# A change to a kernel

A Trainium2 kernel in raw Bass. Each change is traced through the code before it is run; then its result is given, and at the end why.

## The inputs

The reference program's inputs, by name, type and shape:

~~~text
x: float32 [1, 256, 256]
ctx_1024: float32 [1, 4096, 256]
mask_Bx1xS2_bk0: bool [1, 1, 4096]
mask_Bx1xSxS2_bf1: bool [1, 1, 256, 4096]
L0_xattn_W_out: float32 [256, 256]
L0_xattn_scale: float32 []
L0_xattn_log_C: float32 []
L0_attn_w_qkv: float32 [768, 256]
L0_attn_b_qkv: float32 [768]
L0_attn_qn_w: float32 [16]
L0_attn_kn_w: float32 [16]
L0_attn_w_proj: float32 [256, 256]
L0_attn_b_proj: float32 [256]
L0_ffn_weight: float32 [256, 256]
L1_xattn_Wq: float32 [256, 256]
L1_xattn_bq: float32 [256]
L1_xattn_Wk: float32 [256, 256]
L1_xattn_bk: float32 [256]
L1_xattn_Wv: float32 [256, 256]
L1_xattn_bv: float32 [256]
L1_xattn_Wo: float32 [256, 256]
L1_xattn_bo: float32 [256]
L1_attn_Wq: float32 [16, 64, 256]
L1_attn_bq: float32 [16, 64]
L1_attn_Wk: float32 [16, 64, 256]
L1_attn_bk: float32 [16, 64]
L1_attn_Wv: float32 [16, 64, 256]
L1_attn_bv: float32 [16, 64]
L1_attn_proj: float32 [1024, 256]
L1_ffn_g1: float32 [256]
L1_ffn_g2: float32 [256]
L1_ffn_Wq: float32 [256, 256]
L1_ffn_Wkc: float32 [64, 256]
L1_ffn_Wvc: float32 [64, 256]
L1_ffn_Wo: float32 [256, 256]
L1_ffn_Wr: float32 [8, 256]
L1_ffn_expert_bias: float32 [8]
L1_ffn_sW1: float32 [256, 256]
L1_ffn_sW2: float32 [256, 256]
L1_ffn_sW3: float32 [256, 256]
L1_ffn_eW1: float32 [8, 256, 256]
L1_ffn_eW2: float32 [8, 256, 256]
L1_ffn_eW3: float32 [8, 256, 256]
~~~

## The kernel

This version passes the check below. Parts that the changes do not touch are left out, as marked.

~~~python
from contextlib import ExitStack
import numpy as np
import concourse.bass as bass
from concourse import mybir
F32 = mybir.dt.float32
BF16 = mybir.dt.bfloat16
I32 = mybir.dt.int32
U8 = mybir.dt.uint8
ALU = mybir.AluOpType
ACT = mybir.ActivationFunctionType
AX = mybir.AxisListType
P = 128
S = 256
D = 256
S2 = 4096
H = 16
DH = D // H
QT = S // P
KT = D // P
NCH = S2 // P
UNIT_CH = NCH // 2
UNIT_KEYS = UNIT_CH * P
GROUP_CH = 4
GROUPS = UNIT_CH // GROUP_CH
PARTS = 3
MAXROW = 96
LOROW = MAXROW + PARTS
STACK = LOROW + DH
STACK0 = MAXROW + DH
KSPLIT = 1024
SPLITS = S2 // KSPLIT
CBLK = 512
E_T = 8
E_DH = 64
# ... lines 35 to 38 left out
RSQRT_MAGIC = float(0x5F3759DF)
RSQRT_POLY = (0.27406409802012394, (-0.9034915739820695, 1.7067952240054962), (-4.242021545393216, 5.265408709688565))
class Kern:
    def __init__(self, nc, ctx, ins, out):
        self.nc, self.ctx, self.i, self.out = nc, ctx, ins, out
        self.sems = {}
        self.dve_ordered = [0]
        self.pool_ordered = [0]
        self.small_pairs = 0
    def sb(self, name, shape, dt=F32):
        t = self.ctx.enter_context(self.nc.sbuf_tensor("sb_" + name, shape, dt))
        return t
    def sem(self, name):
        if name not in self.sems:
            self.sems[name] = self.ctx.enter_context(self.nc.semaphore(name))
        return self.sems[name]
class Order:
    def __init__(self, eng, sem, count):
        self.eng, self.sem, self.count = eng, sem, count
    def link(self, *several):
        for ins in several:
            self.count[0] += 1
            ins.then_inc(self.sem, 1)
        self.eng.wait_ge(self.sem, self.count[0])
def allocate(k):
    nc = k.nc
    k.kd0 = nc.dram_tensor("k_parts_l0", [8, P // DH, PARTS, DH, KSPLIT], BF16, kind="Internal").ap()
    k.kd1 = nc.dram_tensor("k_parts_l1", [H, PARTS * DH, S2], BF16, kind="Internal").ap()
    k.qd = nc.dram_tensor("q_parts", [2, PARTS, D, S], BF16, kind="Internal").ap()
    k.ps = k.ctx.enter_context(nc.psum_tensor("ps", [P, 8, 512], F32))
    k.x = k.sb("x", [P, QT, D])
    k.ident = k.sb("ident", [P, P])
    k.ident_bf = k.sb("ident_bf", [P, P], BF16)
    k.quad_sum = k.sb("quad_sum", [P, 32])
    k.ones_row = k.sb("ones_row", [1, CBLK])
    k.ln_stats = k.sb("ln_stats", [P, QT, 6])
    k.ln_mv = k.sb("ln_mv", [P, QT, 2])
    k.rs_v = k.sb("rs_v", [P, 64])
    k.rs_y = k.sb("rs_y", [P, 64])
    k.rs_t = k.sb("rs_t", [P, 64])
    k.rs_z = k.sb("rs_z", [P, 64])
    k.rs_w = k.sb("rs_w", [P, 64])
    k.ctx_two = k.sb("ctx_two", [P, KT, CBLK])
    k.xn = k.ctx_two[:, 0, :].rearrange("p (t d) -> p t d", t=QT)
    k.xnT = k.ctx_two[:, 1, :].rearrange("p (t q) -> p t q", t=KT)
    k.o_nat = k.sb("o_nat", [P, QT, D])
    k.oT = k.sb("oT", [P, KT, S])
    k.q_f = k.sb("q_f", [P, KT, S])
    k.q_r = k.sb("q_r", [P, KT, S])
    k.q_p = k.sb("q_p", [P, PARTS, KT, S], BF16)
    k.q_all = k.sb("q_all", [P, H, S], BF16)
    k.q_st = k.sb("q_st", [P, 2, S], BF16)
    k.k_st = k.sb("k_st", [P, 4, UNIT_KEYS], BF16)
    k.v_st = k.sb("v_st", [P, 2, NCH, 32])
    k.v_rows = k.sb("v_rows", [P, NCH, D])
    k.v_proj = k.sb("v_proj", [P, NCH, D])
    k.probs = k.sb("probs", [P, 2, UNIT_KEYS // P, S])
    k.acc_sb = k.sb("acc_sb", [P, 2, S])
    k.rec = k.sb("rec", [P, 2, QT])
    k.keep = k.sb("keep", [P, NCH])
    k.keep_u8 = k.sb("keep_u8", [P, NCH], U8)
    k.l0_scale = k.sb("l0_scale", [P, 1])
    k.x_two = k.sb("x_two", [P, QT, 2 * DH])
    k.l0_logc = k.sb("l0_logc", [P, 1])
    k.cap = k.sb("cap", [P, 1])
    k.neg_cap = k.sb("neg_cap", [P, 1])
    k.b1_k = k.sb("b1_k", [P, KT])
    k.b1_v = k.sb("b1_v", [P, D])
    k.w1_q = k.sb("w1_q", [P, KT, D])
    k.w1_o = k.sb("w1_o", [P, KT, D])
    k.b1_qo = k.sb("b1_qo", [P, 2, D])
    k.any_keep = k.sb("any_keep", [P, QT])
    k.mask_sum = k.sb("mask_sum", [P, QT])
    k.masked_f = k.sb("masked_f", [P, 1])
    k.masked_i = k.sb("masked_i", [1, 1], I32)
    k.m_blk = k.sb("m_blk", [P, 2, QT, S2 // 1024])
    k.m_neg = k.sb("m_neg", [P, 2, QT])
    k.m_res = k.sb("m_res", [P, 2, QT])
    k.m_parts = k.sb("m_parts", [P, 2, QT, PARTS], BF16)
    k.q_m = k.sb("q_m", [P, 2, S], BF16)
# ... lines 119 to 125 stand in the diff
    at = [0]
    def carve(n):
        at[0] += n
        return k.early[:, at[0] - n:at[0]]
    k.w_out0, k.wk1, k.wv1, k.w_ffn0 = [carve(KT * D).rearrange("p (t n) -> p t n", t=KT) for _ in range(4)]
    k.w_qkv0 = carve(KT * 3 * D).rearrange("p (t n) -> p t n", t=KT)
    k.w_proj0 = carve(H // 4 * D)[:, 0:KT * D].rearrange("p (t n) -> p t n", t=KT)
    k.ctx_blk = carve(KT * CBLK).rearrange("p (t n) -> p t n", t=KT)
    k.kd_r = carve(2 * CBLK).rearrange("p (t n) -> p t n", t=2)
    k.kd_bf = carve(PARTS * CBLK).bitcast(BF16).rearrange("p (b s n) -> p b s n", b=2, s=PARTS)
    k.b_qkv0, k.b_proj0 = k.bias_rows[:, 0:3 * D], k.bias_rows[:, 3 * D:4 * D]
    k.e_w = k.early[:, 0:6144].rearrange("p (s t n) -> p s t n", s=3, t=KT)
    k.e_proj = k.early[:, 6144:8192].rearrange("p (t n) -> p t n", t=E_T)
    k.e_bv = k.bias_rows[:, :]
    k.e_bqk = k.sb("e_bqk", [P, 2, E_T])
    k.causal = k.sb("causal", [P, P], BF16)
    k.f_comb = k.sb("f_comb", [P, QT, N_EXP + 1])
    k.f_lg = k.sb("f_lg", [P, QT, N_EXP])
    k.f_rw = k.sb("f_rw", [P, QT, N_EXP])
    k.f_gt = k.sb("f_gt", [P, QT, N_EXP, N_EXP])
    k.f_eq = k.sb("f_eq", [P, QT, N_EXP, N_EXP])
    k.f_low = k.sb("f_low", [P, N_EXP, N_EXP])
    k.f_rank = k.sb("f_rank", [P, QT, N_EXP])
    k.f_sel = k.sb("f_sel", [P, 2, QT, N_EXP])
    k.f_pick = k.sb("f_pick", [P, 2, QT, N_EXP])
    k.f_p = k.sb("f_p", [P, 2, QT])
    k.f_w = k.sb("f_w", [P, 4, QT])
    k.four_mask = k.sb("four_mask", [P, 4])
    k.ones_sq = k.sb("ones_sq", [P, P])
    k.w_qkn = k.sb("w_qkn", [P, 2, DH])
    k.nmax = k.sb("nmax", [P, 2 * H])
    k.sums = k.sb("sums", [P, 2 * H])
    k.inv = k.sb("inv", [P, 2 * H])
    k.w_tern = k.sb("w_tern", [P, KT, D], BF16)
    k.w_sum = k.sb("w_sum", [P, 1])
    k.w_scale = k.sb("w_scale", [P, 1])
    k.w_inv = k.sb("w_inv", [P, 1])
    k.a_scale = k.sb("a_scale", [P, QT])
    k.a_inv = k.sb("a_inv", [P, QT])
    k.a_q = k.sb("a_q", [P, QT, D], BF16)
    k.a_qT = k.sb("a_qT", [P, KT, S], BF16)
    flat = lambda t, dims: t.rearrange(f"p {dims} -> p ({dims})")
    pf = flat(k.probs[:, :, :, :], "b c q")
    k.qk_w = pf[:, 0:1024].rearrange("p (t n) -> p t n", t=QT)
    k.q_four = pf[:, 1024:3072].rearrange("p (e c q) -> p e c q", e=4, c=KT)
    k.o_raw = flat(k.q_p[:, :, :, :], "s t q").bitcast(F32)[:, 0:QT * H * (DH + 1)].rearrange("p (t h c) -> p t h c", t=QT, h=H)
    k.ones_bf = k.q_p.rearrange("p s t q -> p (s t q)")[MAXROW:LOROW, 0:1024]
    k.qk = pf[:, 4096:5120].rearrange("p (t n) -> p t n", t=QT)
    k.qk_sq = pf[:, 5120:6144].rearrange("p (t n) -> p t n", t=QT)
    k.kT_self = pf[:, 6144:6656].rearrange("p (t n) -> p t n", t=KT)
    k.v_self = pf[:, 6656:7680].rearrange("p (t h n) -> p t h n", t=KT, h=H)
    qa = flat(k.q_all[:, :, :], "h q").bitcast(F32)
    k.sp_rows = qa[:, 0:1024].rearrange("p (b e n) -> p b e n", b=2, e=2)
    k.sp_T = qa[:, 1024:2048].rearrange("p (b n) -> p b n", b=2)
    k.e_qT = pf[:, 0:2048].rearrange("p (t q) -> p t q", t=E_T)
    k.e_kT = k.k_st[:, :, :].rearrange("p s n -> p (s n)").bitcast(F32)[:, 0:E_T * S].rearrange("p (t q) -> p t q", q=S)
    k.e_v = pf[:, 4096:6144].rearrange("p (t n) -> p t n", t=KT)
    k.e_oT = pf[:, 6144:8192].rearrange("p (h i c) -> p h i c", h=2 * E_T, c=E_T)
    k.x_ffn = k.o_nat
    k.f_qT = pf[:, 0:512].rearrange("p (t q) -> p t q", t=KT)
    k.f_v = pf[:, 768:896].rearrange("p (t n) -> p t n", t=KT)
    k.f_tanh = pf[:, 1024:2048].rearrange("p (b n) -> p b n", b=2)
    k.f_gate = pf[:, 2048:3072].rearrange("p (b n) -> p b n", b=2)
    k.f_hT = pf[:, 3072:4096].rearrange("p (b t q) -> p b t q", b=2, t=KT)
    fs = vf[:, 6144:8192]
    k.f_wq = fs[:, 0:512].rearrange("p (t n) -> p t n", t=KT)
    k.f_wo = fs[:, 512:1024].rearrange("p (t n) -> p t n", t=KT)
    k.f_wkc = fs[:, 1024:1280].rearrange("p (t n) -> p t n", t=KT)
    k.f_wvc = fs[:, 1280:1408].rearrange("p (t n) -> p t n", t=KT)
    k.f_wr = fs[:, 1408:1424].rearrange("p (t n) -> p t n", t=KT)
    k.f_g = fs[:, 1424:1428].rearrange("p (s t) -> p s t", s=2)
    k.f_be = fs[:, 1428:1436]
    vp = k.v_proj[:, :, :].rearrange("p c d -> p (c d)")
    place = [vp[:, n * 512:(n + 1) * 512] for n in range(16)] + [vf[:, n * 512:(n + 1) * 512] for n in range(11)]
    k.f_exp = [[place[3 * e + w].rearrange("p (t n) -> p t n", t=KT) for w in range(3)] for e in range(N_EXP + 1)]
    k.v_pairs = vf.rearrange("p (g c n) -> p g c n", g=H // 2, c=NCH)
    rows0 = vp[:, 0:2048].bitcast(BF16)
    k.q_rows = rows0[:, 0:QT * (H - 2) * STACK0].rearrange("p (h c) -> p h c", c=STACK0)
    k.q_two = rows0[:, QT * (H - 2) * STACK0:QT * H * STACK0].rearrange("p (h c) -> p h c", c=STACK0)
    k.x_rest = flat(k.q_f[:, :, :], "t q")[:, 0:QT * (D - 2 * DH)].rearrange("p (t n) -> p t n", t=QT)
# ... lines 206 to 251 left out
def load_q_stack(k, sp, layer):
    stored, loaded = k.sem("q_stored"), k.sem("q_loaded")
    sp.wait_ge(stored, 16 * PARTS)
    rows = [(r * DH, r // 2) for r in range(2 * PARTS)] + [(LOROW, 0)]
    for row, p in rows:
        sp.dma_start(k.q_all[row:row + DH, :, :],
                     k.qd[layer, p].rearrange("(h d) q -> d h q", d=DH)).then_inc(loaded, 16)
    assert len(rows) == Q_LOADS
def load_k_unit(k, sp, kd, h, half, slot, loaded):
    ks = slice(half * UNIT_KEYS, (half + 1) * UNIT_KEYS)
    for r in range(PARTS):
        sp.dma_start(k.k_st[2 * DH * r:2 * DH * (r + 1), slot, :], kd[h, 0:2 * DH, ks]).then_inc(loaded, 16)
    sp.dma_start(k.k_st[LOROW:STACK, slot, :], kd[h, 2 * DH:3 * DH, ks]).then_inc(loaded, 16)
# ... lines 265 to 285 left out
def load_block(k, eng, n, blk):
    eng.dma_start(blk[:, n % 3], k.i["ctxT_blocks"][n]).then_inc(k.sem(f"ctxT_in{n % 3}"), 16)
# ... lines 288 to 293 left out
def first_unit(k, h, half):
    if h < 4:
        s = 4 * half + h % 2
        return k.kd0[h // 2, s:s + 3:2]
    return k.kd0[2:4, 4 * half + h - 4]
def late_unit(k, h, half):
    return k.kd0[FIRST_LATE + 2 * half:FIRST_LATE + 2 * half + 2, h - 8]
def load_k0_unit(k, sp, unit, slot, loaded):
    rows = unit.rearrange("b s d n -> (s d) b n")
    dst = k.k_st[:, slot, :].rearrange("p (b n) -> p b n", n=KSPLIT)
    for r in range(PARTS):
        sp.dma_start(dst[2 * DH * r:2 * DH * (r + 1)], rows[0:2 * DH]).then_inc(loaded, 16)
    sp.dma_start(dst[MAXROW:STACK0], rows[2 * DH:3 * DH]).then_inc(loaded, 16)
def split_rows0(k, link, src, dst, done):
# ... lines 308 to 316 left out
    v.tensor_copy(dst[:, :, MAXROW:STACK0], one(0))
    v.tensor_copy(pair(2), twice).then_inc(done, 1)
def stage_cross0(k):
# ... lines 320 to 325 left out
    k_in = [k.sem(f"a_k_in{j}") for j in range(4)]
# ... lines 327 to 330 left out
    blk = late[:, PARTS * KSPLIT:2 * PARTS * KSPLIT].rearrange("p (b n) -> p b n", n=KSPLIT)
# ... lines 332 to 335 left out
    def first_slot(eng, fold, row, part):
        eng.dma_start(k.k_st[row:row + DH, 0, fold * KSPLIT:(fold + 1) * KSPLIT],
# ... lines 338 to 345 left out
    with nc.Block() as block:
        @block.sync
        def _(sp):
            ctx_blocks = i["ctxT"].rearrange("(t p) n -> p t n", p=P)
            def load_first(it, j):
                load_k0_unit(k, sp, first_unit(k, 2 * it + j // 2, j % 2), j, k_in[j])
            def load_late(it, j):
                load_k0_unit(k, sp, late_unit(k, 2 * it + j // 2, j % 2), j, k_in[j])
# ... lines 354 to 357 left out
            def store_kd1(it, j):
                sp.wait_ge(s["kd_split"], 2 * it + j + 1)
                for p in (1, 2, 0):
                    sp.dma_start(k.kd1[8 * j:8 * j + 8, p * DH:(p + 1) * DH, bass.ds(sp.snap(it * CBLK), CBLK)],
# ... lines 362 to 381 left out
            load_block(k, sp, 0, blk)
# ... lines 383 to 388 left out
            for fold in range(2):
                first_slot(sp, fold, MAXROW, 2)
# ... lines 391 to 394 left out
            load_block(k, sp, 1, blk)
# ... lines 396 to 402 left out
            load_block(k, sp, 2, blk)
            store_block(1)
            next_pair(1)
            load_block(k, sp, 3, blk)
# ... lines 407 to 412 left out
            load_block(k, sp, 4, blk)
# ... lines 414 to 421 left out
            load_block(k, sp, 5, blk)
            for n in (2, 3):
                sp.wait_ge(k.sem(f"k0_stored{n % 2}"), blocks_stored(n))
            for j in range(4):
# ... lines 426 to 432 left out
                if j < 2:
                    load_block(k, sp, 6 + j, blk)
# ... lines 435 to 454 left out
        def _(pool):
# ... lines 456 to 470 left out
            def stage(it, b):
# ... lines 472 to 477 left out
                g.tensor_copy(k.q_st[0:STACK0, b, :], k.q_all[0:STACK0, h, :]).then_inc(s["staged"], 1)
# ... lines 479 to 484 left out
        def _(act):
# ... lines 486 to 494 left out
            a.activation(parts[:, 0, 0], blk[:, 0], ACT.Copy).then_inc(s["first_hi"], 1)
# ... lines 496 to 498 left out
            a.activation(parts[:, 0, 1], blk[:, 0], ACT.Copy).then_inc(s["first_mid"], 1)
# ... lines 500 to 506 left out
            a.activation(k.q_st[0:STACK0, :, :].rearrange("p b q -> p (b q)"), turned(1)[:, 0:2 * S], ACT.Copy).then_inc(s["q_first"], 1)
# ... lines 508 to 524 left out
        def _(pe):
# ... lines 526 to 538 left out
            def qk(it, j, g, first):
# ... lines 540 to 545 left out
                elif g == 0:
                    pe.wait_ge(k_in[j], 16 * K_LOADS * (it if j == 0 else it + 1))
# ... lines 548 to 552 left out
                for c in range(GROUP_CH):
                    n = GROUP_CH * g + c
                    last = t.matmul(out[:, c, :], k.k_st[0:STACK0, j, n * P:(n + 1) * P], k.q_st[0:STACK0, j // 2, :],
# ... lines 556 to 607 left out
            def body(it, first, fresh=False):
                for j in range(4):
                    pit, pj = (it - 1, 3) if j == 0 else (it, j - 1)
                    for g, cs in enumerate([[], [0, 1], [2], [3]]):
                        qk(it, j, g, first)
                        for c in cs:
                            if not (first and j == 0):
                                pv(pit, pj, c, fresh if j == 0 else first)
# ... lines 616 to 622 left out
                    if not first:
                        project(it, j, False, fresh)
# ... lines 625 to 652 left out
        def _(dve):
# ... lines 654 to 703 left out
            def split_block(n):
                x, out = blk[:, n % 3], parts[:, n % 2]
# ... lines 706 to 715 left out
            def turned_to_stack(n):
                h0 = 2 if n == 0 else 4 * n
                dve.wait_ge(s["q_turned"], n + 2)
                v.tensor_copy(k.q_all[0:STACK0, h0:4 * n + 4, :].rearrange("p h q -> p (h q)"),
# ... lines 720 to 723 left out
            v.tensor_tensor(blk[:, 0], blk[:, 0], parts[:, 0, 0], ALU.subtract).then_inc(s["first_res"], 1)
# ... lines 725 to 727 left out
            scaled_rows(k.x_two, slice(0, 2 * DH))
            dve.wait_ge(s["first_mid"], 1)
            v.tensor_tensor(parts[:, 0, 2], blk[:, 0], parts[:, 0, 1], ALU.subtract).then_inc(k.sem("k0_split"), 1)
# ... lines 731 to 736 left out
            scaled_rows(k.x_rest, slice(2 * DH, D))
# ... lines 738 to 906 left out
def stage_self0(k):
    nc = k.nc
    vec, sc, t = nc.vector, nc.scalar, nc.tensor
    quad = lambda h: slice(32 * (h // 2 % 4), 32 * (h // 2 % 4) + 32)
    half = lambda h: slice(64 * (h // 4 % 2), 64 * (h // 4 % 2) + 64)
    att = Small(k, [((h, h + 4), q) for h0 in (0, 2, 8, 10) for q in range(QT) for h in (h0, h0 + 1)], False,
                q_of=lambda h, q: k.q_four[half(h), h % 4, h // 8, q * P:(q + 1) * P],
                k_of=lambda h, nk: k.kT_self[half(h), h // 8, 0:nk],
# ... lines 915 to 918 left out
    with nc.Block() as block:
        @block.sync
        def _(sp):
            sp.dma_start(k.mask_u8, k.i["mask_Bx1xSxS2_bf1"].rearrange("a b (t p) n -> p (a b t) n", p=P)).then_inc(k.sem("d_mask_in"), 16)
            for h in range(2):
                for piece in range(3):
                    load_k1_piece(k, sp, h, h, piece, k.sem(f"d_k_in{h}{piece}"))
            sp.dma_start(k.k_st[MAXROW:LOROW, :, :].rearrange("p s (a b) -> p (s a) b", b=1024),
# ... lines 927 to 988 left out
                sc.activation(k.q_four[:, e].rearrange("p c q -> p (c q)"), k.ps[:, 0, :], ACT.Copy, scale=k.four_mask[:, e:e + 1]).then_inc(k.sem("b_qkT_in"), 1)
            small_act(k, act, att)
        @block.vector
        def _(dve):
            link = Order(dve, k.sem("dve_order"), k.dve_ordered).link
            dve.wait_ge(k.sem("a_oT_ps"), 2)
            vec.tensor_copy(k.oT[:, 1, :], k.ps[:, 0, 0:S]).then_inc(k.sem("a_oT"), 1)
            dve.wait_ge(k.sem("a_y"), 1)
            link(vec.tensor_tensor(k.x[:, :, :], k.x[:, :, :], k.ps[:, 6:8, 0:D], ALU.add))
            layer_norm(k, dve, link, k.x, k.xn, k.sem("a_xn"))
            dve.wait_ge(k.sem("a_xnT_ps"), 1)
            vec.tensor_copy(k.xnT[:, :, :].rearrange("p c q -> p (c q)"), k.ps[:, 2, :]).then_inc(k.sem("a_xnT"), 1)
            vec.tensor_scalar(k.w_qkn[:, 0, :], k.w_qkn[:, 0, :], 1.0 / np.sqrt(DH), None, ALU.mult).then_inc(k.sem("b_w"), 1)
            dve.wait_ge(k.sem("c_w_total"), 1)
            link(vec.tensor_scalar(k.w_scale[:, :], k.ps[:, 1, 0:1], 1.0 / (D * D), 1e-8, ALU.mult, ALU.add))
            link(vec.reciprocal(k.w_inv[:, :], k.w_scale[:, :]))
            link(vec.tensor_scalar(k.w_ffn0[:, :, :], k.w_ffn0[:, :, :], k.w_inv[:, 0:1], ROUND, ALU.mult, ALU.add))
            link(vec.tensor_scalar(k.w_ffn0[:, :, :], k.w_ffn0[:, :, :], -ROUND, 1.0, ALU.add, ALU.min))
            link(vec.tensor_scalar(k.w_tern[:, :, :], k.w_ffn0[:, :, :], -1.0, None, ALU.max))
            for q in range(QT):
                dve.wait_ge(k.sem("b_qk"), q + 1)
                vec.tensor_tensor(k.qk[:, q, :], k.ps[:, 3 + q, :], k.b_qkv0[:, 0:2 * D], ALU.add).then_inc(k.sem("b_qk_rows"), 1)
            for q in range(QT):
                dve.wait_ge(k.sem("b_sq"), q + 1)
                link(vec.tensor_reduce(k.rs_v[:, 2 * H * q:2 * H * (q + 1)], k.qk_sq[:, q, :].rearrange("p (h d) -> p h d", d=DH), AX.X, ALU.add))
            link(vec.tensor_scalar(k.rs_v[:, :], k.rs_v[:, :], 1.0 / DH, 1e-6, ALU.mult, ALU.add))
            rsqrt(k, link, 64)
            for q in range(QT):
                heads = lambda a: a[:, q, :].rearrange("p (h d) -> p h d", d=DH)
                dve.wait_ge(k.sem("b_qk_w"), q + 1)
                vec.tensor_tensor(heads(k.qk), heads(k.qk_w), k.rs_y[:, 2 * H * q:2 * H * (q + 1)].unsqueeze(2).to_broadcast([P, 2 * H, DH]),
                                  ALU.mult).then_inc(k.sem("b_qkn"), 1)
            dve.wait_ge(k.sem("d_bias"), QT)
            vec.tensor_reduce(k.masked_f[:, :], k.mask_sum[:, :], AX.X, ALU.add).then_inc(k.sem("d_masked_sum"), 1)
            dve.wait_ge(k.sem("b_v"), 1)
            dve.wait_ge(k.sem("b_v_z"), 1)
            for e in range(2):
                of_par = lambda a: a.rearrange("p (j e d) -> p j e d", e=2, d=DH)[:, :, e, :]
                vec.tensor_tensor(k.v_self.rearrange("p t (j e) n -> p t j (e n)", e=2)[:, :, :, 48 * e:48 * e + DH],
                                  k.ps[:, 5, :].rearrange("p (t j e d) -> p t j e d", t=QT, e=2, d=DH)[:, :, :, e, :],
                                  of_par(k.b_qkv0[:, 2 * D:3 * D]).unsqueeze(1).to_broadcast([P, QT, H // 2, DH]), ALU.add).then_inc(k.sem("b_v_in"), 1)
            dve.wait_ge(k.sem("b_qkT"), 1)
            vec.tensor_copy(k.kT_self[:, :, :].rearrange("p t n -> p (t n)"), k.ps[:, 1, :]).then_inc(k.sem("b_qkT_in"), 1)
            for e in range(2, 4):
                vec.tensor_scalar(k.q_four[:, e].rearrange("p c q -> p (c q)"), k.ps[:, 2, :], k.four_mask[:, e:e + 1], None, ALU.mult).then_inc(k.sem("b_qkT_in"), 1)
            link(vec.tensor_scalar(k.any_keep[:, :], k.mask_sum[:, :], MASKED * (S2 - 0.5), 1.0 / np.sqrt(DH), ALU.is_gt, ALU.mult))
            dve.wait_ge(k.sem("d_total"), 1)
            vec.tensor_scalar(k.masked_i[:, :], k.ps[0:1, 6, 0:1], 0.0, None, ALU.is_lt).then_inc(k.sem("d_masked"), 1)
            small_dve(k, dve, att)
            dve.wait_ge(k.sem("small_out"), att.base + len(att.pairs))
            vec.tensor_copy(k.oT[:, :, :].rearrange("p c q -> p (c q)"), k.ps[:, 4, :]).then_inc(k.sem("b_oT"), 1)
            link(vec.tensor_tensor(k.x[:, :, :], k.x[:, :, :], k.b_proj0.unsqueeze(1).to_broadcast([P, QT, D]), ALU.add))
def split_rows1(vec, link, src, dst, done):
    n = dst.shape[1]
    pair = lambda m: dst[:, :, 2 * m * DH:2 * (m + 1) * DH].rearrange("p h (r c) -> p h r c", r=2)
    one = lambda m: dst[:, :, 2 * m * DH:2 * m * DH + DH]
    twice = src.unsqueeze(2).to_broadcast([P, n, 2, DH])
    link(vec.tensor_copy(pair(0), twice))
    link(vec.tensor_tensor(src, src, one(0), ALU.subtract))
    link(vec.tensor_copy(pair(1), twice))
    link(vec.tensor_tensor(src, src, one(1), ALU.subtract))
    link(vec.tensor_copy(dst[:, :, LOROW:STACK], one(0)))
    vec.tensor_copy(pair(2), twice).then_inc(done, 1)
K_LOADS1 = PARTS + 1
QUARTER = S2 // 4
PIECES1 = ((0, QUARTER), (QUARTER, QUARTER), (UNIT_KEYS, UNIT_KEYS))
def load_k1_piece(k, sp, h, b, piece, loaded):
    key0, n = PIECES1[piece]
    src = k.kd1[h, :, key0:key0 + n]
    dst = k.k_st[:, 2 * b + key0 // UNIT_KEYS, key0 % UNIT_KEYS:key0 % UNIT_KEYS + n]
    for r in range(PARTS):
        sp.dma_start(dst[2 * DH * r:2 * DH * (r + 1), :], src[0:2 * DH, :]).then_inc(loaded, 16)
    sp.dma_start(dst[LOROW:STACK, :], src[2 * DH:3 * DH, :]).then_inc(loaded, 16)
def stage_cross1(k):
    nc = k.nc
    groups = 2 * GROUPS
    units = 2 * groups
    n_m = QT * S2 // 1024
    M_AHEAD = 2
    ACC_BANK, M_BANK, FIRST_BANK = 3, 4, 4
# ... lines 1069 to 1075 stand in the diff
    s = {n: k.sem("d_" + n) for n in (
        "scores", "exp", "pv", "q_staged", "v_staged", "m_scores", "m_read", "m_neg", "m_ops", "m_parts",
        "m_turned", "m_rows", "acc_copied", "sel", "rec", "o_read", "rows", "copies", "q_turned", "q_first", "q_stack")}
    k_in = [[k.sem(f"d_k_in{b}{n}") for n in range(3)] for b in range(2)]
    qm_in = [k.sem(f"d_qm_in{b}") for b in range(2)]
    def scores_bank(u):
        return k.ps[:, SCORE_BANKS[u], :].rearrange("p (c q) -> p c q", q=S)
    def turned(n):
        return k.ps[0:STACK, n, :].bitcast(BF16)
    def pairs_of_heads(eng, body):
        body(0, True, False)
        with eng.Fori(1, H // 2 - 1) as it:
            body(it, False, False)
        body(H // 2 - 1, False, True)
    sums_of_parts = k.ps[:, SUM_BANK, 0:32 * QT].rearrange("p (q n) -> p q n", q=QT)
    def m_banks(idx):
        return slice(M_BANK + 2 * (idx % 2), M_BANK + 2 * (idx % 2) + 2)
    def m_beside(it, b, n, last):
        if n < n_m - M_AHEAD:
            exists, head, idx = not (last and b == 1), ((it, 1) if b == 0 else (it + 1, 0)), M_AHEAD + n
        else:
            exists, head, idx = not last, (it + 1, b), M_AHEAD + n - n_m
        return (head[0], head[1], idx) if exists else None
    with nc.Block() as block:
# ... lines 1100 to 1110 stand in the diff
                for b in range(2):
                    sp.wait_ge(s["m_read"], n_m * 2 * it + n_m * (b - 1))
                    load_q(2 * it + b, b)
# ... lines 1114 to 1121 stand in the diff
            link = Order(pool, k.sem("pool_order"), k.pool_ordered).link
            link(g.memset(k.v_st[:, :, :, :], 0.0))
            link(g.memset(k.v_st[:, :, :, DH], 1.0))
            def stage(h, b, fresh):
                if not fresh:
                    pool.wait_ge(s["scores"], units * h - units)
                    g.tensor_copy(k.q_st[0:STACK, b, :], k.q_all[0:STACK, h, :]).then_inc(s["q_staged"], 1)
                    pool.wait_ge(s["pv"], groups * h - groups)
                g.tensor_copy(k.v_st[:, b, :, 0:DH], k.v_proj[:, :, bass.ds(h * DH, DH)]).then_inc(s["v_staged"], 1)
            def m_parts(h, b):
                ops = 3 * h
                neg, res, out = k.m_neg[:, b], k.m_res[:, b], k.m_parts[:, b]
                pool.wait_ge(s["m_neg"], h + 1)
                g.tensor_tensor(out[:, :, 0], neg, k.ones_sq[:, 0:QT], ALU.mult).then_inc(s["m_ops"], 1)
                pool.wait_ge(s["m_ops"], ops + 1)
                g.tensor_tensor(res, neg, out[:, :, 0], ALU.subtract).then_inc(s["m_ops"], 1)
                pool.wait_ge(s["m_ops"], ops + 2)
                g.tensor_tensor(out[:, :, 1], res, k.ones_sq[:, 0:QT], ALU.mult).then_inc(s["m_ops"], 1)
                pool.wait_ge(s["m_ops"], ops + 3)
                g.tensor_tensor(out[:, :, 2], res, out[:, :, 1], ALU.subtract).then_inc(s["m_parts"], 1)
            stage(0, 0, True)
            stage(1, 1, True)
            pool.wait_ge(s["rows"], 1 + QT)
            split_rows1(g, link, q_rest, k.q_rows1[:, FIRST_ROWS:], s["copies"])
            m_parts(0, 0)
            m_parts(1, 1)
            pool.wait_ge(s["q_stack"], H // 4)
            with pool.Fori(1, H // 2) as it:
                stage(2 * it, 0, False)
                m_parts(2 * it, 0)
                stage(2 * it + 1, 1, False)
                m_parts(2 * it + 1, 1)
        @block.scalar
        def _(act):
            sc = nc.scalar
            act.wait_ge(s["q_turned"], 1)
            sc.activation(k.q_st[0:STACK, :, :].rearrange("p b q -> p (b q)"), turned(FIRST_BANK)[:, 0:2 * S], ACT.Copy).then_inc(s["q_first"], 1)
            for n in range(H // 4):
                h0 = 2 if n == 0 else 4 * n
                act.wait_ge(s["q_turned"], n + 2)
                sc.activation(k.q_all[0:STACK, h0:4 * n + 4, :].rearrange("p h q -> p (h q)"), turned(n)[:, (h0 - 4 * n) * S:4 * S], ACT.Copy
                              ).then_inc(s["q_stack"], 1)
            def body(it, first, last):
                for b in range(2):
                    h = 2 * it + b
                    if not (first and b == 0):
                        copy_acc(h - 1, 1 - b)
                    for u in range(units):
                        act.wait_ge(s["scores"], units * h + u + 1)
                        if u % 2 == 0 and not (first and b == 0):
                            act.wait_ge(s["pv"], groups * h - groups + u // 2 + 1)
                        sc.activation(probs[:, u // 2, 2 * (u % 2):2 * (u % 2) + 2, :], scores_bank(u), ACT.Exp).then_inc(s["exp"], 1)
                        if u == 2 and not (first and b == 0):
                            copy_out(h - 1)
                    if not (last and b == 1):
                        m_rows(h + 1, 1 - b, first and b == 0)
            def m_rows(h, b, fresh=False):
                act.wait_ge(s["m_turned"], h + 1)
                if fresh:
                    act.wait_ge(s["q_first"], 1)
                else:
                    act.wait_ge(s["q_staged"], h - 1)
                sc.activation(k.q_st[MAXROW:LOROW, b, :], k.ps[MAXROW:LOROW, TURN_BANK, 0:S], ACT.Copy).then_inc(s["m_rows"], 1)
            def copy_acc(h, b):
                act.wait_ge(s["pv"], groups * h + groups)
                sc.activation(k.acc_sb[:, b, :], k.ps[:, ACC_BANK, 0:S], ACT.Copy).then_inc(s["acc_copied"], 1)
            def copy_out(h):
                act.wait_ge(s["sel"], h + 1)
                sc.activation(k.o_raw[:, :, bass.ds(h, 1), :], sums_of_parts[:, :, 0:DH + 1].unsqueeze(2), ACT.Copy).then_inc(s["o_read"], 1)
            m_rows(0, 0, True)
            pairs_of_heads(act, body)
            copy_acc(H - 1, 1)
        @block.tensor
        def _(pe):
            t = nc.tensor
            def turn_first():
                for h in range(2):
                    for q in range(QT):
                        last = t.transpose(turned(FIRST_BANK)[:, (h * QT + q) * P:(h * QT + q + 1) * P],
                                           k.q_rows1[:, q * 2 + h, :], k.ident_bf[:, :])
                last.then_inc(s["q_turned"], 1)
            def turn(n):
                pe.wait_ge(s["copies"], 1)
                for h in range(4):
                    if 4 * n + h < 2:
                        continue
                    for q in range(QT):
                        last = t.transpose(turned(n)[:, (h * QT + q) * P:(h * QT + q + 1) * P],
                                           k.q_rows1[:, FIRST_ROWS + q * (H - 2) + 4 * n + h - 2, :], k.ident_bf[:, :])
                last.then_inc(s["q_turned"], 1)
# ... lines 1212 to 1236 stand in the diff
                        last = t.matmul(out[:, half, :], k.ident_bf[:, :], k.mask_bias[:, q, key0:key0 + 512], start=False, stop=True)
                last.then_inc(s["m_scores"], 1)
            def m_turn(it, b, begin=False):
                h = 2 * it + b
                pe.wait_ge(s["m_parts"], h + 1)
                if not begin:
                    pe.wait_ge(s["exp"], units * h - 2)
                for q in range(QT):
                    last = t.matmul(k.ps[MAXROW:LOROW, TURN_BANK, q * P:(q + 1) * P], k.m_parts[:, b, q, :], k.ident_bf[:, :],
                                    start=True, stop=True)
                last.then_inc(s["m_turned"], 1)
            def qk(it, b, u, masked, first):
                h, j = 2 * it + b, 2 * b + u // groups
                if u == 0:
                    pe.wait_ge(s["m_rows"], h + 1)
                if u in (0, 4, 8):
                    pe.wait_ge(k_in[b][u // 4], 16 * K_LOADS1 * (it + 1))
                if u == 5 and not (first and b == 0):
                    pe.wait_ge(s["o_read"], h)
                elif u in BEFORE and (u > 1 or not (first and b == 0)):
                    pe.wait_ge(s["exp"], units * h + BEFORE[u] + 1)
                out = scores_bank(u)
                for c in range(2):
                    ch = 2 * (u % groups) + c
                    last = t.matmul(out[:, c, :], k.k_st[0:STACK, j, ch * P:(ch + 1) * P], k.q_st[0:STACK, b, :],
                                    start=True, stop=not masked)
                    if masked:
                        ch = 2 * u + c
                        for q in range(QT):
                            last = t.matmul(out[:, c, q * P:(q + 1) * P], k.mask_bias[:, q, ch * P:(ch + 1) * P],
                                            k.ident_bf[:, :], start=False, stop=(q == QT - 1))
                last.then_inc(s["scores"], 1)
            def pv(h, b, g, first):
                pe.wait_ge(s["exp"], units * h + 2 * g + 2)
                if g == 0:
                    pe.wait_ge(s["v_staged"], h + 1)
                    if not first:
                        pe.wait_ge(s["acc_copied"], h)
                for m in range(GROUP_CH):
                    last = t.matmul(k.ps[32 * m:32 * m + 32, ACC_BANK, 0:S], k.v_st[:, b, GROUP_CH * g + m, :], probs[:, g, m, :],
                                    start=(g == 0), stop=(g == groups - 1))
                last.then_inc(s["pv"], 1)
            def sel(h, b, at_end=False):
                pe.wait_ge(s["acc_copied"], h + 1)
                pe.wait_ge(s["exp"], units * H if at_end else units * h + units + 1)
                for q in range(QT):
                    last = t.matmul(sums_of_parts[:, q, :], k.acc_sb[:, b, q * P:(q + 1) * P], k.quad_sum[:, :], start=True, stop=True)
                last.then_inc(s["sel"], 1)
            def all_heads(masked):
                keep_busy(k, 4, 6, D)
                pe.wait_ge(k.sem("c_aq"), 1)
                o = k.ps[:, 2, :].bitcast(BF16)
                for q in range(QT):
                    for c in range(KT):
                        last = t.transpose(o[:, c * S + q * P:c * S + (q + 1) * P], k.a_q[:, q, c * P:(c + 1) * P], k.ident_bf[:, :])
                last.then_inc(k.sem("c_aqT_ps"), 1)
                pe.wait_ge(k.sem("c_aqT"), 1)
                rows_linear(k, k.a_qT, KT, k.w_tern, None, 3, k.sem("c_y"))
                keep_busy(k, 5, 6)
                pe.wait_ge(k.sem("c_xn"), QT)
                transpose_rows(k, k.xn, 2, k.sem("c_xnT_ps"))
                pe.wait_ge(k.sem("c_xnT"), 1)
                rows_linear(k, k.xnT, KT, k.w1_q, None, 3, k.sem("d_q"))
                keep_busy(k, 2, 6)
                pe.wait_ge(s["rows"], 1)
                turn_first()
                for idx in range(n_m):
                    m_scores(0, 0, idx, masked, True, True)
                    if idx in (4, 6):
                        turn(idx - 4)
                        turn(idx - 3)
                for idx in range(M_AHEAD):
                    m_scores(0, 1, idx, masked, True, True)
                pe.wait_ge(s["q_stack"], H // 4)
                m_turn(0, 0, True)
                def body(it, first, last):
                    for b in range(2):
                        h = 2 * it + b
                        behind = not (first and b == 0)
                        def m_next(n):
                            at = m_beside(it, b, n, last)
                            if at:
                                m_scores(*at, masked, first)
# ... lines 1320 to 1325 left out
                        qk(it, b, 0, masked, first)
                        qk(it, b, 1, masked, first)
                        qk(it, b, 2, masked, first)
# ... lines 1329 to 1332 left out
                        qk(it, b, 3, masked, first)
                        qk(it, b, 4, masked, first)
                        qk(it, b, 5, masked, first)
                        pv(h, b, 0, not behind)
                        pv(h, b, 1, not behind)
                        qk(it, b, 6, masked, first)
                        m_next(4)
                        m_next(5)
                        qk(it, b, 7, masked, first)
                        qk(it, b, 8, masked, first)
                        qk(it, b, 9, masked, first)
                        pv(h, b, 2, not behind)
                        pv(h, b, 3, not behind)
                        qk(it, b, 10, masked, first)
                        qk(it, b, 11, masked, first)
                        m_next(6)
                        m_next(7)
                        qk(it, b, 12, masked, first)
                        qk(it, b, 13, masked, first)
                        pv(h, b, 4, not behind)
                        pv(h, b, 5, not behind)
                        qk(it, b, 14, masked, first)
                        qk(it, b, 15, masked, first)
# ... lines 1356 to 1363 left out
            masked = pe.value_load(k.masked_i[0:1, 0:1], min_val=0, max_val=1)
            with pe.If(masked):
# ... lines 1366 to 1369 left out
        def _(dve):
            v = nc.vector
            link = Order(dve, k.sem("dve_order"), k.dve_ordered).link
            def m_read(h, b, idx):
                blk, q = divmod(idx, QT)
                dve.wait_ge(s["m_scores"], n_m * h + idx + 1)
                v.tensor_reduce(k.m_blk[:, b, q, blk:blk + 1], k.ps[:, m_banks(idx), :].rearrange("p b n -> p (b n)"), AX.X, ALU.max
# ... lines 1377 to 1415 left out
            link(v.memset(k.q_rows1[:, :, MAXROW:LOROW], 0.0))
# ... lines 1417 to 1422 left out
            split_rows1(v, link, k.x_two.rearrange("p t (h d) -> p (t h) d", d=DH), k.q_rows1[:, 0:FIRST_ROWS], s["rows"])
            for ins in scaled(q_rest.rearrange("p (t h) d -> p t (h d)", t=QT), 2 * DH, D):
                ins.then_inc(s["rows"], 1)
            for idx in range(n_m):
                m_read(0, 0, idx)
            m_all(0, 0)
            for idx in range(M_AHEAD):
                m_read(1, 1, idx)
# ... lines 1431 to 1441 left out
def load_late_weights(k, sp):
# ... lines 1443 to 1453 left out
    for half in range(2):
        sp.dma_start(k.f_wkc[:, :, half * E_DH:(half + 1) * E_DH],
# ... lines 1456 to 1475 left out
def stage_self1(k):
# ... lines 1477 to 1479 left out
    half = lambda h: slice(E_DH * (h % 2), E_DH * (h % 2) + E_DH)
    two_banks = lambda n: k.ps[:, 2 * (n % 2):2 * (n % 2) + 2, 0:S]
    turned = lambda n: k.ps[:, 6 + n % 2, :]
    causal = Small(k, by_two(2 * E_T), True,
                   q_of=lambda h, q: k.e_qT[half(h), h // 2, q * P:(q + 1) * P],
                   k_of=lambda h, nk: k.e_kT[half(h), h // 2, 0:nk],
# ... lines 1486 to 1488 left out
    latent = Small(k, by_two(F_H), False,
                   q_of=lambda h, q: k.f_qT[half(h), h // 2, q * P:(q + 1) * P],
                   k_of=lambda h, nk: k.e_kT[half(h), 0, 0:nk],
                   v_of=lambda h, c: k.f_v[:, c, :],
                   out_of=lambda h, q, r: k.ps[half(h), 4, (h // 2) * S + q * P:(h // 2) * S + (q + 1) * P],
# ... lines 1494 to 1506 left out
    with nc.Block() as block:
# ... lines 1508 to 1531 left out
        def _(pe):
# ... lines 1533 to 1535 left out
            for n, (w, m) in enumerate(jobs):
                if n >= 4:
                    wait_evacuated(pe, n)
                if w < 2:
                    for half in range(2):
                        tile = 2 * m + half
                        for c in range(KT):
                            last = t.matmul(k.ps[:, 4 + n % 4, half * S:(half + 1) * S], k.e_w[:, w, c, tile * P:(tile + 1) * P],
                                            k.xnT[:, c, :], start=(c == 0), stop=(c == KT - 1))
                else:
                    cols = slice((m % 2) * 512, (m % 2 + 1) * 512)
# ... lines 1547 to 1623 left out
        def _(act):
            for n in by_act:
                w, m = jobs[n]
                act.wait_ge(k.sem("e_job"), n + 1)
                for half in range(2):
                    tile = 2 * m + half
                    ins = sc.activation(k.e_kT[:, tile, :], k.ps[:, 4 + n % 4, half * S:(half + 1) * S],
# ... lines 1631 to 1651 left out
        def _(dve):
# ... lines 1653 to 1655 left out
            for n in by_dve:
                w, m = jobs[n]
                dve.wait_ge(k.sem("e_job"), n + 1)
                if w == 0:
                    for half in range(2):
                        ins = v.tensor_scalar(k.e_qT[:, 2 * m + half, :], k.ps[:, 4 + n % 4, half * S:(half + 1) * S],
                                              k.e_bqk[:, 0, 2 * m + half:2 * m + half + 1], 1.0 / np.sqrt(E_DH), ALU.add, ALU.mult)
                else:
                    cols = slice((m % 2) * 512, (m % 2 + 1) * 512)
# ... lines 1665 to 1762 left out
def lay_out(inputs):
# ... lines 1764 to 1779 left out
    for n, c in (("bq", "cols"), ("bk", "cols"), ("bv", "row")):
# ... lines 1781 to 1806 left out
~~~

## The check

Each version is built for the chip and then run in the instruction-level simulator with its race detector on. The run must end, and the outputs must be finite and agree with the reference within bounds. A version can fail by a data race, a semaphore race, a deadlock, NaN or inf, wrong values, a read of memory that it has not written, or a refusal by the build. The simulator fills memory that was never written with NaN and refuses most reads of bytes that still belong to an earlier tile.

## Change 1, to the kernel above

~~~diff
--- before.py
+++ after.py
@@ -119,7 +119,6 @@
     vf = k.v_rows[:, :, :].rearrange("p c d -> p (c d)")
     k.mask_bias = vf[:, 0:4096].bitcast(BF16).rearrange("p (t n) -> p t n", t=QT)
     k.q_rows1 = vf[:, 4096:6144].bitcast(BF16)[:, 0:QT * H * STACK].rearrange("p (h c) -> p h c", c=STACK)
-    k.k_m = vf[:, 4096:6144].bitcast(BF16).rearrange("p (b n) -> p b n", b=2)
     k.mask_u8 = vf[:, 4096:6144].bitcast(U8).rearrange("p (t n) -> p t n", t=QT)
     k.early = k.sb("early", [P, 8192])
     k.bias_rows = k.sb("bias_rows", [P, 4 * D])
@@ -1069,7 +1068,6 @@
     SCORE_BANKS = (0, 1, 2) + tuple((u + 1) % 3 for u in range(3, units))
     SUM_BANK, TURN_BANK = 0, 2
     BEFORE = {0: -2, 1: -1, 3: 1, 4: 2} | {u: u - 3 for u in range(6, units)}
-    HALF_ROWS = 64
     FIRST_ROWS = 2 * QT
     q_rest = k.xn.rearrange("p t d -> p (t d)")[:, 0:QT * (H - 2) * DH].rearrange("p (h d) -> p h d", d=DH)
     probs = k.probs[:, :, :, :].rearrange("p b (g c) q -> p (b g) c q", c=GROUP_CH)
@@ -1100,11 +1098,7 @@
         @block.sync
         def _(sp):
             def load_q(h, b):
-                for row in (0, HALF_ROWS):
-                    sp.dma_start(k.q_m[row:row + HALF_ROWS, b, :], k.q_all[0:HALF_ROWS, h, :]).then_inc(qm_in[b], 16)
-            def load_k_m(h, b):
-                for row in (HALF_ROWS, HALF_ROWS + 2 * DH):
-                    sp.dma_start(k.k_m[row:row + 2 * DH, b, :], k.kd1[h, 0:2 * DH, UNIT_KEYS:S2]).then_inc(qm_in[b], 16)
+                sp.dma_start(k.q_m[0:MAXROW, b, :], k.q_all[0:MAXROW, h, :]).then_inc(qm_in[b], 16)
             load_late_weights(k, sp)
             sp.wait_ge(s["q_stack"], H // 4)
             with sp.Fori(1, H // 2) as it:
@@ -1114,8 +1108,6 @@
                     for piece in range(3):
                         sp.wait_ge(s["scores"], 2 * units * it - 2 * units + units * b + (4, 8, 16)[piece])
                         load_k1_piece(k, sp, 2 * it + b, b, piece, k_in[b][piece])
-                        if piece == 0:
-                            load_k_m(2 * it + b, b)
         @block.gpsimd
         def _(pool):
             g = nc.gpsimd
@@ -1212,25 +1204,22 @@
             def m_scores(it, b, idx, masked, first, begin=False):
                 h = 2 * it + b
                 blk, q = divmod(idx, QT)
-                fresh = first and h < 2
+                rows = k.q_st if first and h < 2 else k.q_m
                 if idx == 0 and begin:
                     pe.wait_ge(s["q_first"], 1)
                     pe.wait_ge(k_in[b][2], 16 * K_LOADS1)
                 elif idx == 0:
-                    pe.wait_ge(qm_in[b], 64 * it)
+                    pe.wait_ge(qm_in[b], 16 * it)
+                    pe.wait_ge(k_in[b][2], 16 * K_LOADS1 * (it + 1))
                 if idx % 4 == 0:
                     pe.wait_ge(k_in[b][idx // 4], 16 * K_LOADS1 * (it + 1))
                 if not (begin and b == 0 and idx < 2):
                     pe.wait_ge(s["m_read"], n_m * h + idx - 1)
                 out = k.ps[:, m_banks(idx), :]
                 key, qs = slice(blk * 512, (blk + 1) * 512), slice(q * P, (q + 1) * P)
-                if fresh:
-                    for half in range(2):
-                        last = t.matmul(out[:, half, :], k.q_st[0:MAXROW, b, qs], k.k_st[0:MAXROW, 2 * b + half, key],
-                                        start=True, stop=not masked)
-                else:
-                    t.matmul(out[:, 0, :], k.q_m[0:HALF_ROWS, b, qs], k.k_st[0:HALF_ROWS, 2 * b, key], start=True, stop=not masked)
-                    last = t.matmul(out[:, 1, :], k.q_m[HALF_ROWS:P, b, qs], k.k_m[HALF_ROWS:P, b, key], start=True, stop=not masked)
+                for half in range(2):
+                    last = t.matmul(out[:, half, :], rows[0:MAXROW, b, qs], k.k_st[0:MAXROW, 2 * b + half, key],
+                                    start=True, stop=not masked)
                 if masked:
                     for half in range(2):
                         key0 = half * UNIT_KEYS + blk * 512
~~~

### Trace

**Step 1. The diff in order.**
- `allocate`: removes the alias `k.k_m`, a BF16 view of `vf[:, 4096:6144]`. `q_rows1` and `mask_u8` keep those bytes.
- `stage_cross1` constants: removes `HALF_ROWS = 64`.
- sync block, `load_q`: two 64-row copies become one copy of `q_all[0:MAXROW]` to `q_m[0:MAXROW]`, so `qm_in[b]` receives 16 per call. `load_k_m` is removed.
- sync loop: the `load_k_m` call after piece 0 is removed, so `qm_in[b]` loses 32 per trip.
- `m_scores`: `fresh` becomes `rows`, which is `q_st` for the first two heads and `q_m` later. The wait on `qm_in[b]` goes from `64 * it` to `16 * it`. A wait on `k_in[b][2]` for `16 * K_LOADS1 * (it + 1)` is added at idx 0. All heads now contract 96 rows against `k_st` slots `2 * b` and `2 * b + 1`.

**Step 2. Constants.** S2 = 4096 gives NCH = 32, UNIT_CH = 16, GROUPS = 4 and UNIT_KEYS = 2048. In `stage_cross1`, `groups = 2 * GROUPS` = 8 and `units = 2 * groups` = 16. `n_m = QT * S2 // 1024` = 8, and `K_LOADS1 = PARTS + 1` = 4, so one piece adds 64 to its semaphore. `PIECES1` is keys 0 to 1023, 1024 to 2047 and 2048 to 4095. Piece 2 lands in slot `2 * b + 1`.

**Step 3. The removed alias.** Do any printed lines still use `k_m` or `HALF_ROWS`? The printed users were `load_k_m`, `load_q` and the else arm of `m_scores`, all rewritten. Some lines of the stage are left out and cannot be inspected. Nothing printed leaves a dangling name.

**Step 4. Is the new `load_q` legal and counted properly?** Both sides are [96, 256] BF16 in SBUF, starting at partition 0 and inside 128 partitions. The loop `sp.Fori(1, H // 2)` calls `load_q(2 * it + b, b)` once per trip, so trip 1 brings `qm_in[b]` to 16, trip 2 to 32 and trip 7 to 112. The wait `16 * it` asks for exactly these totals, each the whole completion count that the Trainium skill's DMA page requires. The new count agrees.

**Step 5. Are the 96 rows sensible operands?** `split_rows1` puts the three query parts in rows 0 to 95, each doubled; `load_k1_piece` puts the first two key parts in each 32-row block of rows 0 to 95. The `fresh` arm already formed this product, so rows of the two operands pair up. Both start at partition 0, and each `out[:, half, :]` is one 512-column bank. The operands are legal and the maximum over them is meaningful.

**Step 6. Can `q_m` be overwritten under a reader?** `load_q` waits for `m_read` at `n_m * 2 * it + n_m * (b - 1)`. For it = 1, b = 0 that is 8, which is all blocks of head 0. For b = 1 it is 16. In general every block of head `2 * it + b - 1` has been read, hence those of the earlier head in slot b as well. The matmuls finish before their reductions, so the slot is free.

**Step 7. When is the new wait on `k_in[b][2]` first asked to see a later head?** `m_beside(it, b, n, last)` has n_m - M_AHEAD = 6. For n = 6 it returns head `(it + 1, b)` with idx `M_AHEAD + n - n_m` = 0. In the first pass, `body(0, True, False)`, b = 0, `m_next(6)` therefore calls `m_scores(1, 0, 0, masked, True)`. There h = 2, so `first and h < 2` is false, and `begin` is false. The `elif idx == 0` arm emits:
- `pe.wait_ge(qm_in[b], 16 * it)`, asking for 16;
- `pe.wait_ge(k_in[b][2], 16 * K_LOADS1 * (it + 1))`, asking for 128.

The earlier calls of this pass, n = 0 to 5, are head 1 with idx 2 to 7. They use `q_st` and wait on pieces 0 and 1 of slot b = 1 at 64, met by the loads of `stage_self0`.

**Step 8. Who brings `k_in[0][2]` to 128?** `stage_self0` loads all three pieces of heads 0 and 1 on `d_k_in{h}{piece}`, which leaves `d_k_in02` at 64. The next 64 come from the sync loop, trip it = 1, b = 0, piece 2. Before that load stands `sp.wait_ge(s["scores"], 2 * units * it - 2 * units + units * b + (4, 8, 16)[piece])`. The numbers are 32 - 32 + 0 + 16 = 16.

**Step 9. How far is `scores` at that point?** Only `qk` increments `scores`, one per unit. The printed body order for one head is `qk` 10, `qk` 11, `m_next(6)`, `m_next(7)`, `qk` 12, `qk` 13, two `pv`, `qk` 14, `qk` 15. When the tensor queue arrives at `m_next(6)` of head 0, units 0 to 11 have been issued, so `scores` can reach 12. Pieces 0 and 1 need 4 and 8 and are loaded. Piece 2 needs 16, and the last four increments come from `qk` calls behind the wait itself.

**Step 10. Can anything break the circle?** The wait is on the tensor engine's own stream, ahead of `qk` 12. The Trainium skill's tensor-engine page allows only weight loads to be pulled ahead of running matmuls; matmuls stay in program order, so `qk` 12 to 15 cannot pass. The sync queue is stopped at its scores wait for piece 2. No other printed line adds to `scores`. `masked` only selects a branch around the same `all_heads` order, so both values meet it. The old code avoided this wait because the second half came from `k_m`, loaded right after piece 0 at `scores` 4.

**Step 11. Would the added wait have been optional?** The matmul at idx 0 now reads slot 1, which piece 2 fills, so the wait guards a true dependence: slot 1 still holds head 0's keys, which `qk` 12 to 15 must read. The circle comes from the data placement, and it holds on every schedule.

**Step 12. Remaining places.** The `idx % 4 == 0` wait repeats piece 0 at 128 for idx 0, which is met after `scores` 4. For idx 4 it asks for piece 1, loaded after 8. Neither adds a block. The `m_read` wait at idx 0 of head 2 is 8 * 2 - 1 = 15, supplied by head 1's reductions.

**Step 13. Weighing.** No printed access before this point is altered in a way that races or reads unwritten bytes. The forecast is a hang in the first body pass: the tensor engine waiting for `k_in[0][2]` at 128, the sync queue waiting for `scores` at 16, with only 12 available. It is certain on every schedule and comes before any wrong value could be stored.

Verdict before the run: it deadlocks (chance of passing: 3 in 100).

### Result

The version deadlocked.

~~~text
DeadlockException: Deadlock detected!
simulate(): machine quiescent with 20 timeline(s) still parked — deadlock:
  core 0 I-2614: parked on SemWait { wait: SyncWait { sync_type: semaphore, id: 187, ant_name: Some("d_scores"), wait_mode: sem_ge_imm, wait_value: Some(13), wait_reg: None }, receive_overhead_ns: 8 }
  core 0 I-4650: parked on SemWait { wait: SyncWait { sync_type: semaphore, id: 153, ant_name: Some("d_k_in02"), wait_mode: sem_ge_imm, wait_value: Some(128), wait_reg: None }, receive_overhead_ns: 12 }
  core 0 I-5579: parked on SemWait { wait: SyncWait { sync_type: semaphore, id: 192, ant_name: Some("d_m_scores"), wait_mode: sem_ge_imm, wait_value: Some(17), wait_reg: None }, receive_overhead_ns: 7 }
[cut]
~~~

## Trying a fix

Steps 7 to 10 found this: I-4650 is the tensor wait for `d_k_in02` at 128; I-2614 is ScalarE needing score 13, I-5579 VectorE needing block 17. The message is cut. Consecutive 1024-key blocks let idx 0 need only piece 0, without a second key copy.

~~~diff
--- before.py
+++ after.py
@@ -1211,17 +1211,17 @@
                 elif idx == 0:
                     pe.wait_ge(qm_in[b], 16 * it)
-                    pe.wait_ge(k_in[b][2], 16 * K_LOADS1 * (it + 1))
-                if idx % 4 == 0:
-                    pe.wait_ge(k_in[b][idx // 4], 16 * K_LOADS1 * (it + 1))
+                if idx in (0, 2, 4):
+                    pe.wait_ge(k_in[b][idx // 2], 16 * K_LOADS1 * (it + 1))
                 if not (begin and b == 0 and idx < 2):
                     pe.wait_ge(s["m_read"], n_m * h + idx - 1)
                 out = k.ps[:, m_banks(idx), :]
-                key, qs = slice(blk * 512, (blk + 1) * 512), slice(q * P, (q + 1) * P)
+                slot, col = divmod(blk * 1024, UNIT_KEYS)
+                qs = slice(q * P, (q + 1) * P)
                 for half in range(2):
-                    last = t.matmul(out[:, half, :], rows[0:MAXROW, b, qs], k.k_st[0:MAXROW, 2 * b + half, key],
+                    last = t.matmul(out[:, half, :], rows[0:MAXROW, b, qs], k.k_st[0:MAXROW, 2 * b + slot, col + half * 512:col + (half + 1) * 512],
                                     start=True, stop=not masked)
                 if masked:
                     for half in range(2):
-                        key0 = half * UNIT_KEYS + blk * 512
+                        key0 = blk * 1024 + half * 512
                         last = t.matmul(out[:, half, :], k.ident_bf[:, :], k.mask_bias[:, q, key0:key0 + 512], start=False, stop=True)
                 last.then_inc(s["m_scores"], 1)
~~~

Before `qk` 12 only idx 0 and 1 of the later head run, and they need piece 0, released at 4 new scores. Idx 2 needs piece 1; idx 4 needs piece 2, both asked for in the next head's body, after all 16 scores. Four blocks still cover 4096 keys once, and the mask columns follow them. The risk is a left-out line that assumes the old pairing; the row maximum itself does not depend on it. Chance of passing: 90 in 100.

The patched version passed the check.

The pass confirms in the simulator that the circle is gone. That the new key blocks and mask columns agree is read from the code, where both start at key `blk * 1024 + half * 512`; the pass alone does not show it, since the result does not say whether the masked arm ran. The patched version was not run on a chip. It cures the fault and gives up no part of the change. The kept `begin` wait on `k_in[b][2]` now asks for more than idx 0 reads; `k_in[b][0]` is enough there. That the idx 2 and 4 waits fall in the next head's body rests on left-out calls.

## Why change 1 failed

A wait must not stand on a stream ahead of the increments that release what it waits for. The rule comes from the code's semaphores and the tensor engine's program order. Before the change `k_m`, loaded right after piece 0, supplied the second half of each block, so idx 0 of a later head needed nothing of piece 2.

Dropping the wait alone would read head 0's keys. A chip would hang too (not run): the Trainium skill's hang page names unsatisfiable semaphore waits as a cause.

The trace in hindsight. Steps 8 and 9 decided it, with 16 needed and 12 available; the 16 comes from the code, since the sync wait is not in the shown part of the message.

Two steps contain false words. Step 6: "every block of head `2 * it + b - 1` has been read". The wait value is 8 * (2 * it + b - 1), which covers heads up to `2 * it + b - 2`; for `it` = 1, `b` = 0 it is 8, head 0 only. The slot is still free.

Step 7: "wait on pieces 0 and 1 of slot b = 1". Of idx 2 to 7 only idx 4 waits there, on piece 1. The calls for n = 0 to 3 likely lie in left-out lines, as does the tensor engine's call of `body`. The deadlock and the pass of the patched version bear out the circle of steps 7 to 10.

To carry over. When a software-pipelined consumer is changed to read a buffer that a later load refills, compare the count that load waits for with the increments issued on the consumer's own stream before the new wait.
